# A change to a kernel

A Trainium2 kernel in raw Bass. Each change is traced through the code before it is run; then its result is given, and at the end why.

## The inputs

From the reference program:

~~~python
kernel_name = 'mk_early_fusion_d2_tok_img256_r4_790c99'
~~~

The reference program's inputs, by name, type and shape:

~~~text
x: float32 [64, 64, 64, 4]
txt: float32 [64, 32, 64]
L0_tok_W: float32 [128, 4]
L0_tok_b: float32 [128]
L0_attn_Win: float32 [64, 64]
L0_attn_bin_: float32 [64]
L0_attn_Wout: float32 [64, 64]
L0_attn_bout: float32 [64]
L0_attn_A: float32 [4, 64, 64]
L0_attn_Bm: float32 [4, 64, 64]
L0_attn_Cm: float32 [4, 64, 64]
L0_attn_Dm: float32 [4, 64, 64]
L0_ffn_gate_w: float32 [64, 16]
L0_ffn_gate_b: float32 [16]
L0_ffn_w1: float32 [16, 64, 128]
L0_ffn_b1: float32 [16, 128]
L0_ffn_w2: float32 [16, 128, 64]
L0_ffn_b2: float32 [16, 64]
L0_ffn_gamma: float32 [64]
L0_ffn_beta: float32 [64]
L1_attn_Wq: float32 [64, 512]
L1_attn_bq: float32 [512]
L1_attn_Wk: float32 [64, 512]
L1_attn_bk: float32 [512]
L1_attn_Wv: float32 [64, 512]
L1_attn_bv: float32 [512]
L1_attn_Wu: float32 [512, 64]
L1_attn_bu: float32 [64]
L1_ffn_U_i: float32 [64, 64]
L1_ffn_V_i: float32 [64, 64]
L1_ffn_b_i: float32 [64]
L1_ffn_U_f: float32 [64, 64]
L1_ffn_V_f: float32 [64, 64]
L1_ffn_b_f: float32 [64]
L1_ffn_U_c: float32 [64, 64]
L1_ffn_V_c: float32 [64, 64]
L1_ffn_b_c: float32 [64]
L1_ffn_U_o: float32 [64, 64]
L1_ffn_V_o: float32 [64, 64]
L1_ffn_b_o: float32 [64]
~~~

## The kernel

This version passes the check below. Parts that the changes do not touch are left out, as marked.

~~~python
from contextlib import ExitStack
import concourse.bass as bass
from concourse import mybir
F32 = mybir.dt.float32
F32R = mybir.dt.float32r
BF16 = mybir.dt.bfloat16
ALU = mybir.AluOpType
ACT = mybir.ActivationFunctionType
AX_X = mybir.AxisListType.X
def early_fusion(nc, x, txt, tok_W, tok_b, Win, bin_, Wout, bout, A, Bm, Cm, Dm,
                 gate_w, gate_b, w1, b1, w2, b2, gamma, beta,
                 Wq, bq, Wk, bk, Wv, bv, Wu, bu,
                 U_i, V_i, b_i, U_c, V_c, b_c, U_o, V_o, b_o, out):
    NB, TX, D, NF = x.shape
    TT = txt.shape[1]
    T = TX + TT
    NM = T // 2
    NK = NM // 2
    TOK = T * NB
    L = A.shape[0]
    HD = tok_W.shape[0]
    E, _, F = w1.shape
# ... lines 23 to 26 left out
    CH = 8
    NC = NM // CH
    KC = 4
    NJ = NK // KC
    QM = 4
    NQ = NM // QM
    RB = 32
    NR = T // RB
    GA = 16
    NG = NR * NB // GA
    WBW = T // 2 + T - 1
    assert NB == 64 and D == 64 and F == 128 and T % 4 == 0 and NK % KC == 0
    with ExitStack() as ctx:
        def sb(name, shape, dt=F32):
            return ctx.enter_context(nc.sbuf_tensor(name, shape, dt))
        def sem(name):
            return ctx.enter_context(nc.semaphore(name))
        H = sb("H", [128, NM, D])
        X = sb("X", [128, NM, D])
        UT = sb("UT", [128, NK, 2, D])
        UF = sb("UF", [128, NK, 128])
        Y1 = sb("Y1", [128, NM * D])
        Y2 = sb("Y2", [128, NM * D])
        XC = sb("XC", [128, NM * D])
        BIG = sb("BIG", [128, 32 * D * NF])
# ... lines 52 to 57 stand in the diff
        ii = sb("ii", [128, D], F32R)
        o128 = sb("o128", [128, 128])
        cD = sb("cD", [128, 1])
        mhalf = sb("mhalf", [128, 64])
        wtok = sb("wtok", [128, NF + 1])
        wm = sb("wm", [128, NF + 1])
        bds = sb("bds", [128, L + 2, 128])
        bdt = sb("bdt", [128, L + 2, 128])
        binr = sb("binr", [128, D])
        boutr = sb("boutr", [128, D])
        Am = sb("Am", [D, 2, L, D])
        Am2 = sb("Am2", [D, 2, L, D])
        Cs = sb("Cs", [D, L, D])
        Gk = sb("Gk", [D, L, T])
        BB = sb("BB", [D, L, 2, D])
        WB = sb("WB", [128, L, WBW + 1])
        scr = sb("scr", [128, 1])
        lnab = sb("lnab", [128, L, 2])
        Cx = sb("Cx", [128, T])
        st = sb("st", [128, 4, NM])
# ... lines 78 to 83 left out
        gs = sb("gs", [128, 8, NM])
# ... lines 85 to 87 left out
        bet = sb("bet", [128, D])
# ... lines 89 to 102 left out
        def S(name):
            if name not in sems:
                sems[name] = sem(name)
            return sems[name]
# ... lines 107 to 117 left out
        XF = XD[0:D + 1, :]
        CW = 1024
        bdf = [t[:, :, :].rearrange("p a c -> p (a c)") for t in (bds, bdt)]
        Xcen, Xsqr, Xnrm = [t.rearrange("p (m d) -> p m d", d=D) for t in (bdf[0][:, 0:512], bdf[1][:, 0:512], Y1[:, 2560:3072])]
        XFc = XF.rearrange("p (c k a t) -> p c k a t", c=NC, a=2, t=128)
        AO = XD
        XA = BIG[:, 2048:2048 + TOK]
        XAb = XA.rearrange("p (b t) -> p b t", t=T)
# ... lines 126 to 149 left out
        def ssm_scale(pool, l, j):
# ... lines 151 to 153 left out
            pool.tensor_tensor(st[:, 3, sj], st[:, 2, sj], mhalf[:, 0:KC * 2], ALU.pow).then_inc(S("s_r"), 1)
            pool.wait_ge(S("s_r"), n + 1)
            pool.tensor_tensor(ssm_cols(UT, j).rearrange("p (a d) -> p a d", d=D),
                               XC[:, j * 512:j * 512 + 512].rearrange("p (a d) -> p a d", d=D),
                               st[:, 3, sj].unsqueeze(2).to_broadcast([128, KC * 2, D]), ALU.mult).then_inc(S("s_un"), 1)
        def ssm_cols(t, j):
            return t[:, j * KC:(j + 1) * KC, :, :].rearrange("p k h d -> p (k h d)")
        def ln_dve(dve, p, src, ready, order=range(NC), between=None):
            def front(i, c):
# ... lines 163 to 165 left out
                dve.tensor_reduce(st[:, 0, sc], src[:, sc, :], AX_X, ALU.add).then_inc(S("ln_s"), 1)
                dve.wait_ge(S("ln_s"), n)
                dve.scalar_tensor_tensor(XC[:, c * 512:c * 512 + 512].rearrange("p (a d) -> p a d", d=D),
                                         st[:, 0, sc].unsqueeze(2).to_broadcast([128, CH, D]), -1.0 / D, src[:, sc, :],
                                         ALU.mult, ALU.add).then_inc(S("ln_c"), 1)
            def back(i, c):
# ... lines 172 to 174 left out
                dve.tensor_reduce(st[:, 2, sc], Y2[:, c * 512:c * 512 + 512].rearrange("p (a d) -> p a d", d=D),
                                  AX_X, ALU.add).then_inc(S("ln_v0"), 1)
                dve.wait_ge(S("ln_v0"), n)
                dve.tensor_scalar(st[:, 2, sc], st[:, 2, sc], 1.0 / D, EPS, ALU.mult, ALU.add).then_inc(S("ln_v"), 1)
# ... lines 179 to 185 left out
        def ln_act(act, p, order=range(NC), between=None):
            for i, c in enumerate(order):
                act.wait_ge(S("ln_c"), p * NC + i + 1)
# ... lines 189 to 191 left out
        def ln_pool(pool, p, dst, order=range(NC)):
            for i, c in enumerate(order):
# ... lines 194 to 196 left out
                pool.tensor_tensor(st[:, 3, sc], st[:, 2, sc], mhalf[:, 0:CH], ALU.pow).then_inc(S("ln_r"), 1)
                pool.wait_ge(S("ln_r"), n)
                pool.tensor_tensor(dst(c), XC[:, c * 512:c * 512 + 512].rearrange("p (a d) -> p a d", d=D),
                                   st[:, 3, sc].unsqueeze(2).to_broadcast([128, CH, D]), ALU.mult).then_inc(S("ln_o"), 1)
# ... lines 201 to 208 left out
        nsq = (T - 1).bit_length() - 1
# ... lines 210 to 219 left out
        def xs_pe(pe, lnp, after):
            for c in range(NC):
# ... lines 222 to 224 left out
                for k in range(4):
                    last = pe.transpose(PS[:, 4 + c % 2, k * 128:k * 128 + 128],
                                        X[:, c * CH + 2 * k:c * CH + 2 * k + 2, :].rearrange("p m d -> p (m d)"), ident[:, :])
# ... lines 228 to 249 left out
        GPART = ((0, 2 * CH), (2 * CH, NM))
# ... lines 251 to 263 left out
            JOBS.append(JOBS[-1] + un[3] // 4)
        LAGS = ((1, 2, 2), (2, 3, 4), (2, 3, 4))
        def due(x, us, k):
            return [u for u in us if u + LAGS[UNITS[u][0]][k] == x and (k < 2 or UNITS[u][6])]
        TAIL_DVE = {0: (2, 3), 1: (4, 5), 2: (6, 7), 3: (8, 9, 10), 4: (11, 12), 5: (13, 14)}
        TAIL_POOL = {2: ("pw0", "mu0", "ga"), 4: ("pw1", "mu1")}
        TAIL_ACT = {2: 0, 4: 1}
        EARLY = {46: ((0, 0),), 47: ((0, 1),), 91: ((4, 0),), 92: ((4, 1),), 93: ((5, 0),), 94: ((5, 1),)}
        NPR = NQ * E // 2
        AT = (3 * E - 1, NPR - 1)
        LS0 = 3 * E + 11
        XS = T // 3
        LS1 = NPR + 1
        NSLOT = LS1 + T - XS
        POOLX = NPR
        SB = [E * (j + 1) for j in range(NC)]
        LATER = dict(s0=-5, k0=-4, k1=-4, s1=2, k2=3, k3=3, k4=4, k5=4, sq0=4, k6=5, k7=5, pw0=5, mu0=6, ga=6, k8=8, k9=8, k10=9,
                     sq1=9, k11=10, k12=10, pw1=10, mu1=11, out=13, t0=14, t1=14, k13=14, k14=14)
        def settle_slot(j, p):
# ... lines 283 to 293 stand in the diff
        LAST_C = [LAST_O[-1] + 1, LAST_O[-1] + 2]
        def gate_pair(k):
            return (k + 1) % 2
        def in_unit(i, *parts):
            return [(c, p) for c in XU for p in parts if XU[c][p] == i]
        def settling(g, *parts):
            return [(j, p) for j in range(NC) for p in parts if settle_slot(j, p) == g and (j < NC - 1 or p in ("s0", "k0", "k1"))]
        def residual(g, *parts):
            return [(c, p) for c in range(NC) for p in parts if XB[c] is not None and XB[c] + (XALONE if XB[c] >= NPR else XLATER)[p] == g]
        def step_at(g):
            return g - LS0 if LS0 <= g < LS0 + XS else g - LS1 + XS if g >= LS1 else None
        def units_of(r):
            return [u for u in range(len(UNITS)) if min(UNITS[u][0], 1) == r]
        def begins(g):
            return g == 0 or g - 1 in AT
        def pair_ends(g):
            return g in AT or g == NPR - 1
        def shared(k):
            return 4 * k < XS
        def first_unit(G):
            return [un[1] for un in UNITS].index(G)
# ... lines 315 to 323 left out
        def spread_a(u, k):
            return stat_a(u, k).unsqueeze(3).to_broadcast([128, 2, UNITS[u][3], UNITS[u][4]])
        JR2 = JOBS[[un[0] for un in UNITS].index(2)]
# ... lines 327 to 343 left out
        def _(sp):
            sp.dma_start(wtok[:, 0:NF], tok_W).then_inc(S("ld_tok"), 16)
            sp.dma_start(wtok[:, NF:NF + 1], tok_b.rearrange("(p a) -> p a", a=1)).then_inc(S("ld_tok"), 16)
            xv = x.rearrange("b (m s) i f -> s b m (i f)", s=2)
            for c in XFOLD:
                for s in range(2):
                    sp.dma_start(Xr[64 * s:64 * s + 64, c * CH:(c + 1) * CH, :],
                                 xv[s, :, c * CH:(c + 1) * CH, :]).then_inc(S("ld_x%d" % c), 16)
            tv = txt.rearrange("b (m s) d -> s b m d", s=2)
            for s in range(2):
                sp.dma_start(H[64 * s:64 * s + 64, TX // 2:NM, :], tv[s]).then_inc(S("ld_txt"), 16)
            sp.wait_ge(S("bds0"), 1)
            for s in range(2):
                r = slice(64 * s, 64 * s + 64)
                sp.dma_start(bds[r, 0, r], Win).then_inc(S("ld_bd"), 16)
                sp.dma_start(bds[r, 1:L + 1, r], Dm.rearrange("l o i -> o l i")).then_inc(S("ld_bd"), 16)
                sp.dma_start(bds[r, L + 1, r], Wout).then_inc(S("ld_bd"), 16)
            sp.dma_start(binr[:, :], bin_.rearrange("(a n) -> a n", a=1).to_broadcast([128, D])).then_inc(S("ld_bd"), 16)
            sp.dma_start(boutr[:, :], bout.rearrange("(a n) -> a n", a=1).to_broadcast([128, D])).then_inc(S("ld_bd"), 16)
            for s in range(2):
                sp.dma_start(W1f[64 * s:64 * s + 64, :, :],
                             w1.rearrange("e h f -> h e f")).then_inc(S("ld_w1"), 16)
                sp.dma_start(GWs[64 * s:64 * s + 64, :], gate_w).then_inc(S("ld_w1"), 16)
            sp.dma_start(W10, w1[:, 0, :].rearrange("(a e) f -> a e f", a=1).to_broadcast([128, E, F])).then_inc(S("ld_w1"), 16)
            sp.dma_start(gw0[:, :], gate_w[0:1, :].to_broadcast([128, E])).then_inc(S("ld_w1"), 16)
            sp.dma_start(w2s[:, :, :], w2.rearrange("e f h -> f e h")).then_inc(S("ld_moe"), 16)
            sp.wait_ge(S("b2z"), 1)
            for m in range(CH):
                sp.dma_start(b2d[m:128:CH, m, :], b2).then_inc(S("ld_moe"), 16)
            for k in range(3):
                sp.dma_start(b3[:, k, :], (bq, bk, bv)[k].rearrange("(c p) -> p c", p=128), allow_slow_non_contiguous=True).then_inc(S("ld_at"), 16)
                sp.dma_start(W3s[:, k, :], (Wq, Wk, Wv)[k]).then_inc(S("ld_at"), 16)
            sp.dma_start(bus[0:D, 0:1], bu.rearrange("(p a) -> p a", a=1)).then_inc(S("ld_at"), 16)
            sp.dma_start(Wus[:, :, :], Wu.rearrange("(c p) o -> p c o", p=128)).then_inc(S("ld_at"), 16)
            for g, (u, v, b) in enumerate(((U_i, V_i, b_i), (U_c, V_c, b_c), (U_o, V_o, b_o))):
                sp.dma_start(U3[0:D, g, :], u).then_inc(S("ld_ls"), 16)
                sp.dma_start(U3[D:D + 1, g, :], b.rearrange("(a n) -> a n", a=1)).then_inc(S("ld_ls"), 16)
                for h in range(2):
                    sp.dma_start(V3[64 * h:64 * h + 64, g, :], v).then_inc(S("ld_ls"), 16)
            for t, v, n in ((gbr, gate_b, E), (gam, gamma, D), (bet, beta, D)):
                sp.dma_start(t[:, :], v.rearrange("(a n) -> a n", a=1).to_broadcast([128, n])).then_inc(S("ld_moe"), 16)
            sp.wait_ge(S("w1c"), 2)
            for h in range(2):
                sp.dma_start(W1f[64 * h:64 * h + 1, :, :], b1.rearrange("(a e) f -> a e f", a=1)).then_inc(S("ld_b1"), 16)
# ... lines 388 to 393 stand in the diff
                elif n >= NS:
                    sp.wait_ge(S("m_x"), n - NS + 1)
                q, p = n // (E // 2), n % (E // 2)
                for h in range(2):
                    sp.dma_start(GB[64 * h:64 * h + 64, n % NS, :],
                                 gd[q // 2, 2 * p + h:2 * p + h + 1, q % 2 * 512:q % 2 * 512 + 512].to_broadcast([64, 512])).then_inc(S("gb%d" % (n % NS)), 16)
            for n in range(NQ * E // 2):
                if n == 0:
# ... lines 402 to 407 stand in the diff
                if n == 2 * E:
# ... lines 409 to 418 stand in the diff
            done = {}
            def seq(ins, name):
                done[name] = done.get(name, 0) + 1
                ins.then_inc(S(name), 1)
                pool.wait_ge(S(name), done[name])
            seq(pool.memset(bds[:, :, :], 0.0), "bds0")
            seq(pool.memset(ident[:, :], 0.0), "id0")
            seq(pool.affine_select(out=ident[:, :], in_=ident[:, :], compare_op=ALU.not_equal, fill=1.0,
                               base=0, pattern=[[-1, 128]], channel_multiplier=1), "ident")
            seq(pool.memset(o128[:, :], 1.0 / HD), "cst")
            seq(pool.memset(cD[:, :], 1.0 / D), "cst")
            seq(pool.memset(mhalf[:, :], -0.5), "cst")
            seq(pool.memset(WB[:, :, :], 0.0), "cst")
            seq(pool.memset(lnab[:, :, 0], 1.0 / D), "cst")
            seq(pool.memset(lnab[:, :, 1], EPS), "cst")
            seq(pool.memset(lnab[:, L - 1, 0:1], (1.0 + EPS) / D), "cst")
# ... lines 435 to 440 stand in the diff
                    seq(pool.memset(zo[64 * h:64 * h + 1, k:k + 1], 1.0 * k), "zo")
            seq(pool.memset(mask[:, :], 0.0), "mask")
            seq(pool.memset(valid[:, :], 1.0), "mask")
            for h in range(NP):
                r = slice(RB * h, RB * h + RB)
                seq(pool.affine_select(out=mask[r, :], in_=mask[r, :], compare_op=ALU.is_gt, fill=NEG, base=0,
                                   pattern=[[-1, RB]], channel_multiplier=1), "mask")
                seq(pool.affine_select(out=valid[r, :], in_=valid[r, :], compare_op=ALU.is_gt, fill=0.0, base=0,
                                   pattern=[[0, 1]], channel_multiplier=1), "mask")
            seq(pool.memset(maskT[:, :, :], 0.0), "mask")
            for h in range(128 // RB):
                r = slice(RB * h, RB * h + RB)
                seq(pool.affine_select(out=maskT[r, :, :], in_=maskT[r, :, :], compare_op=ALU.is_gt, fill=NEG, base=0,
                                   pattern=[[0, NP], [1, RB]], channel_multiplier=-1), "mask")
            seq(pool.memset(bus[D:128, :], 0.0), "bus0")
# ... lines 456 to 461 stand in the diff
                seq(pool.tensor_scalar(t, t, f, None, ALU.mult), "wsc")
# ... lines 463 to 478 stand in the diff
                dst = (Ygam, Ynrm)[r]
                if part[0:2] == "sq":
                    pool.wait_ge(S("ln_c"), no)
                    pool.tensor_tensor(Ysqr[:, r, :, :], Ycen[:, r, :, :], Ycen[:, r, :, :], ALU.mult).then_inc(S("ln_q"), 1)
                elif part[0:2] == "pw":
                    pool.wait_ge(S("ln_v"), no)
                    pool.tensor_tensor(st[:, 3, ln_part(r)], st[:, 2, ln_part(r)], mhalf[:, 0:CH], ALU.pow).then_inc(S("ln_r"), 1)
                elif part[0:2] == "mu":
                    pool.wait_ge(S("ln_r"), no)
                    pool.tensor_tensor(dst, Ycen[:, r, :, :], st[:, 3, ln_part(r)].unsqueeze(2).to_broadcast([128, CH, D]),
                                       ALU.mult).then_inc(S("ln_o"), 1)
                else:
                    pool.wait_ge(S("ln_o"), no)
                    pool.tensor_tensor(dst, dst, gam[:, :].unsqueeze(1).to_broadcast([128, CH, D]), ALU.mult).then_inc(S("f_g"), 1)
            def normed(c, part):
                if part == "sq":
                    pool.wait_ge(S("x_c"), c + 1)
                    pool.tensor_tensor(Xsqr, Xcen, Xcen, ALU.mult).then_inc(S("x_q"), 1)
                elif part == "pw":
                    pool.wait_ge(S("x_v"), c + 1)
                    pool.tensor_tensor(st[:, 3, x_part()], st[:, 2, x_part()], mhalf[:, 0:CH], ALU.pow).then_inc(S("x_r"), 1)
                else:
# ... lines 501 to 503 left out
                    pool.tensor_tensor(Xnrm, Xcen, st[:, 3, x_part()].unsqueeze(2).to_broadcast([128, CH, D]), ALU.mult).then_inc(S("x_o"), 1)
# ... lines 505 to 509 left out
            def attend(us):
                for u in span_of(us):
# ... lines 512 to 514 left out
                    if UNITS[us[0]][0]:
                        for part in TAIL_POOL.get(u - us[0], ()):
                            settle(NC - 1, part)
                        for c, part in in_unit(u - us[0], "pw", "mu"):
                            normed(c, part)
            ahead = POOLX
            for g in range(NSLOT):
                if begins(g) and g:
                    pool.wait_ge(S("a_z"), JOBS[units_of(AT.index(g - 1))[-1] + 1])
                if g >= POOLX and g < NPR:
                    end = min(a for a in AT[1:] + (NPR - 1,) if a >= g)
# ... lines 526 to 528 left out
                for c, part in residual(g, "pw", "mu"):
                    if part == "pw" or c not in (4, 5):
# ... lines 531 to 533 left out
                if g in AT:
                    attend(units_of(AT.index(g)))
        @block.scalar
        def _(act):
# ... lines 538 to 547 left out
            for i, c in enumerate(XFOLD):
                act.wait_ge(S("ld_x%d" % c), 32)
                act.activation(H[:, c * CH:(c + 1) * CH, :].rearrange("p m d -> p (m d)"), xcol(c, 0), ACT.Identity,
# ... lines 551 to 559 left out
            with act.Fori(0, L) as l:
# ... lines 561 to 601 left out
            def relu(n, part):
# ... lines 603 to 609 left out
                elif part == 1:
# ... lines 611 to 652 left out
            def squares(j, r):
                act.wait_ge(S("ln_c"), ln_no(j, r))
# ... lines 655 to 676 left out
            def attend(us):
                for x in span_of(us):
# ... lines 679 to 695 left out
                    for c, part in in_unit(x - 1 - us[0], "sq"):
# ... lines 697 to 700 left out
                    for c, part in in_unit(x - us[0], "c0"):
# ... lines 702 to 705 left out
            def tanh_gates(t):
# ... lines 707 to 710 left out
                else:
                    act.activation(Tb[:, t % 2, 0:2 * HN], PS[:, 2 + gate_pair(k), 2 * HN * s:2 * HN * (s + 1)], ACT.Tanh).then_inc(S("l_t"), 1)
                    act.wait_ge(S("l_vo"), t - XS + 1)
# ... lines 714 to 718 left out
            for g in range(NSLOT):
# ... lines 720 to 722 left out
                early = g < NPR and g % (E // 2) == 2 and g >= E // 2 and (g // (E // 2)) * (E // 2) - 1 not in AT
                if early:
                    product_out(g // (E // 2) - 1)
                n = g - 1 if g - 1 < NPR and not begins(g) else None
# ... lines 727 to 736 left out
                for c, part in residual(g, "c0", "sq"):
                    if part == "c0":
# ... lines 739 to 748 left out
                if pair_ends(g) and g < NPR:
# ... lines 750 to 754 left out
                if t in LAST_C:
                    last_out(LAST_C.index(t))
                if g in AT:
                    act.wait_ge(S("gdw"), 16 * NC)
                    (attend0, attend)[AT.index(g)](units_of(AT.index(g)))
        @block.vector
        def _(dve):
# ... lines 762 to 768 left out
            def krylov(i):
                m = 1 << i
                nm = min(m, T - m)
# ... lines 772 to 776 left out
            for i, c in enumerate(XFOLD):
                dve.wait_ge(S("tok0"), i + 1)
                hc = H[:, c * CH:(c + 1) * CH, :].rearrange("p m d -> p (m d)")
                for f in range(1, NF):
                    if f > 1:
                        dve.wait_ge(S("tokf"), (NF - 1) * i + f - 1)
                    dve.scalar_tensor_tensor(hc, xcol(c, f), wm[:, f:f + 1], hc, ALU.mult, ALU.add).then_inc(S("tokf"), 1)
                krylov(i)
            def ready(c):
                if c in XFOLD:
                    dve.wait_ge(S("tokf"), (NF - 1) * (XFOLD.index(c) + 1))
                else:
                    dve.wait_ge(S("ld_txt"), 32)
            ln_dve(dve, 0, H, ready, FOLD, lambda i: krylov(i + len(XFOLD)) if i + len(XFOLD) <= nsq else None)
            dve.wait_ge(S("p_w"), 1)
            dve.wait_ge(S("cst"), 8)
            pw = PS[:, 3, 0:L * T].rearrange("p (l t) -> p l t", l=L)
            dve.tensor_copy(WB[0:64, :, T // 2:T // 2 + T - 1], pw[0:64, :, 0:T - 1]).then_inc(S("p_wb"), 1)
            dve.tensor_copy(WB[64:128, :, T:T + T // 2 - 1], pw[64:128, :, 0:T // 2 - 1]).then_inc(S("p_wb"), 1)
# ... lines 796 to 798 left out
            dve.wait_ge(S("ld_bd"), 16 * 8)
            for j in range(NJ):
                dve.wait_ge(S("w_mm"), j + 1)
                dve.tensor_tensor(ssm_cols(UT, j).rearrange("p (a d) -> p a d", d=D),
                                  PS[:, j % 3, :].rearrange("p (a d) -> p a d", d=D),
                                  binr[:, :].unsqueeze(1).to_broadcast([128, KC * 2, D]), ALU.add).then_inc(S("w_u"), 1)
            with dve.Fori(0, L) as l:
                dve.wait_ge(S("s_cps"), l + 1)
                dve.tensor_copy(Cx[:, :], PS[:, 6, 0:T]).then_inc(S("s_cc"), 1)
                def back(j):
# ... lines 809 to 811 left out
                    dve.tensor_reduce(st[:, 2, sj], Y2[:, j * 512:j * 512 + 512].rearrange("p (a d) -> p a d", d=D),
                                      AX_X, ALU.add).then_inc(S("s_v0"), 1)
                    dve.wait_ge(S("s_v0"), n)
                    dve.tensor_scalar(st[:, 2, sj], st[:, 2, sj], lnab[:, bass.ds(l, 1), 0], lnab[:, bass.ds(l, 1), 1],
                                      ALU.mult, ALU.add).then_inc(S("s_v"), 1)
                for j in range(NJ):
# ... lines 818 to 826 left out
                    dve.tensor_reduce(st[:, 0, sj], y3, AX_X, ALU.add).then_inc(S("s_s"), 1)
                    dve.wait_ge(S("s_s"), n)
                    dve.scalar_tensor_tensor(XC[:, j * 512:j * 512 + 512].rearrange("p (a d) -> p a d", d=D),
                                             st[:, 0, sj].unsqueeze(2).to_broadcast([128, KC * 2, D]), -1.0 / D, y3,
                                             ALU.mult, ALU.add).then_inc(S("s_c"), 1)
                back(NJ - 1)
            dve.wait_ge(S("hb"), 1)
            for j in range(NJ):
                dve.wait_ge(S("o_mm"), j + 1)
                hv = view_km(H)[:, j * KC:(j + 1) * KC, :, :]
                dve.tensor_tensor(hv, PS[:, j % 3, :].rearrange("p (k h d) -> p k h d", h=2, d=D), hv, ALU.add).then_inc(S("o_h"), 1)
            ln_dve(dve, 1, H, lambda c: dve.wait_ge(S("o_h"), 2 * (c % (NC // 2)) + 2))
            def gate(p, k):
                a, b = GPART[p]
                n = b - a
                def tile(i):
                    return Y1[:, NM * E * i:NM * E * (i + 1)].rearrange("p (m e) -> p m e", e=E)[:, a:b, :]
                def stat(i):
                    return gs[:, i, a:b]
                def spread(i):
                    return stat(i).unsqueeze(2).to_broadcast([128, n, E])
                LG, SC, K1, K2 = tile(0), tile(1), tile(2), tile(3)
                revb = rev[:, :].unsqueeze(1).to_broadcast([128, n, E])
# ... lines 850 to 852 left out
                elif k == GEXP:
# ... lines 854 to 856 left out
                if k == 0:
                    op = dve.tensor_tensor(LG.rearrange("p (q r) e -> p q r e", r=2), lps,
                                           gbr[:, :].unsqueeze(1).unsqueeze(1).to_broadcast([128, n // 2, 2, E]), ALU.add)
                elif k in (1, 7):
                    op = dve.tensor_reduce(stat(k // 7), LG, AX_X, ALU.max)
                elif k in (2, 8):
                    op = dve.tensor_tensor(SC, LG, spread(k // 8), ALU.is_equal)
                elif k in (3, 9):
                    op = dve.tensor_tensor(SC, SC, revb, ALU.mult)
                elif k in (4, 10):
                    op = dve.tensor_reduce(stat(2), SC, AX_X, ALU.max)
                elif k in (5, 11):
                    op = dve.tensor_tensor(K1 if k == 5 else K2, revb, spread(2), ALU.is_equal)
                elif k == 6:
                    op = dve.scalar_tensor_tensor(LG, K1, -3e38, LG, ALU.mult, ALU.add)
                elif k == 12:
                    op = dve.tensor_tensor(stat(3), stat(1), stat(0), ALU.subtract)
                elif k == 13:
                    op = dve.tensor_scalar(stat(5), stat(4), 1.0, None, ALU.add)
                elif k == 14:
                    op = dve.reciprocal(stat(6), stat(5))
                elif k == 15:
                    op = dve.tensor_tensor(stat(7), stat(4), stat(6), ALU.mult)
                elif k < 18:
# ... lines 881 to 887 left out
            def weights():
# ... lines 889 to 896 left out
                for k in range(2):
                    t = slice(0, 2) if k == 0 else slice(2, 3)
                    n = (2 - k) * NP
                    dve.tensor_tensor(W3T[:, t, :, :].rearrange("p a c d -> p (a c) d"), PS[:, 6 + k, 0:n * D].rearrange("p (c d) -> p c d", d=D),
                                      s3[:, 2 * NP * k:2 * NP * k + n].unsqueeze(2).to_broadcast([128, n, D]), ALU.add).then_inc(S("W3T"), 1)
# ... lines 902 to 906 left out
                    dve.wait_ge(S("rev"), E)
                if c >= 2:
                    for k in range((0, 6, 13, 17)[c - 2], (6, 13, 17, GOPS)[c - 2]):
                        gate(0, k)
            xs_dve(dve, first_gates)
            gate(1, 0)
            def settle(j, k):
                def step(*ks):
                    return k in ks
                if step(0, 1, 2, 3):
                    q, odd = k // 2, k % 2
                    ps = PS[:, 7, :].rearrange("p (m a d) -> p m a d", a=2, d=D)[:, :, odd, :]
                    y = Ysum[:, q * QM:(q + 1) * QM, :]
                    if odd:
                        dve.wait_ge(S("mo_y"), 4 * j + k)
                        dve.tensor_tensor(y, ps, y, ALU.add).then_inc(S("mo_y"), 1)
                    else:
                        dve.wait_ge(S("mo_tp"), 2 * j + q + 1)
# ... lines 925 to 930 stand in the diff
                r = 0 if k < 8 else 1
                src = H[:, bass.ds(j * CH, CH), :] if r else Ysum
                if step(4, 9):
                    if not r:
                        dve.wait_ge(S("mo_y"), 4 * j + 4)
                    dve.tensor_reduce(st[:, 0, ln_part(r)], src, AX_X, ALU.add).then_inc(S("ln_s"), 1)
                if step(5, 10):
                    dve.wait_ge(S("ln_s"), ln_no(j, r))
                    dve.scalar_tensor_tensor(Ycen[:, r, :, :], st[:, 0, ln_part(r)].unsqueeze(2).to_broadcast([128, CH, D]), -1.0 / D,
                                             src, ALU.mult, ALU.add).then_inc(S("ln_c"), 1)
                if step(6, 11):
                    dve.wait_ge(S("ln_q"), ln_no(j, r))
                    dve.tensor_reduce(st[:, 2, ln_part(r)], Ysqr[:, r, :, :], AX_X, ALU.add).then_inc(S("ln_v0"), 1)
                if step(7, 12):
                    dve.wait_ge(S("ln_v0"), ln_no(j, r))
                    dve.tensor_scalar(st[:, 2, ln_part(r)], st[:, 2, ln_part(r)], 1.0 / D, EPS, ALU.mult, ALU.add).then_inc(S("ln_v"), 1)
                if step(13, 14):
                    a = k - 13
# ... lines 949 to 952 left out
            def weigh(n):
# ... lines 954 to 957 left out
                dve.tensor_tensor(Rb[:, n % 4, :], XD[:, q * 512:(q + 1) * 512], GB[:, n % NS, :], ALU.mult).then_inc(S("m_x"), 1)
            def bias_in(c):
                dve.wait_ge(S("b2x"), c + 1)
                xc = X[:, c * CH:(c + 1) * CH, :]
# ... lines 962 to 983 left out
            def masked(u):
# ... lines 985 to 987 left out
                dve.tensor_tensor(Pb[u % 3].rearrange("p a (q c) -> p (a q) c", q=4), PS[:, 0:2, :].rearrange("p a (q c) -> p (a q) c", q=4),
                                  maskT[:, :, :].rearrange("p h i -> p (h i)").unsqueeze(1).to_broadcast([128, 8, 128]), ALU.add).then_inc(S("st_ev"), 1)
# ... lines 990 to 1012 left out
                    if x - 2 in us:
                        z_out(x - 2, 0)
                    if x in us:
                        less_max(x)
                    if x - 2 in us:
                        z_out(x - 2, 2)
                    if x - 1 in us:
                        keys_out(x - 1)
                    if x in us and x:
                        total(x)
            def attend(us):
                for x in span_of(us):
                    if x - 1 in us:
                        total(x - 1)
                    if x in us:
                        less_max(x)
                    for u in due(x, us, 0):
                        keys_out(u)
                    for u in due(x, us, 1):
# ... lines 1032 to 1038 stand in the diff
                ps = PS[:, x_bank(c), :].rearrange("p (m a d) -> p m a d", a=2, d=D)
                hc = H[:, q * QM:(q + 1) * QM, :]
                if a == 0:
                    dve.wait_ge(S("ao_tp"), q + 1)
                else:
                    dve.wait_ge(S("a_h"), 2 * q + 1)
                dve.tensor_tensor(hc, ps[:, :, a, :], hc, ALU.add).then_inc(S("a_h"), 1)
            def norm(c, k):
                h = H[:, c * CH:(c + 1) * CH, :]
                if k == 0:
                    dve.wait_ge(S("a_h"), 4 * c + 4)
                    dve.tensor_reduce(st[:, 0, x_part()], h, AX_X, ALU.add).then_inc(S("x_s"), 1)
                if k == 1:
                    dve.wait_ge(S("x_s"), c + 1)
                    if c:
                        dve.wait_ge(S("x_o"), c)
                    dve.scalar_tensor_tensor(Xcen, st[:, 0, x_part()].unsqueeze(2).to_broadcast([128, CH, D]), -1.0 / D, h,
                                             ALU.mult, ALU.add).then_inc(S("x_c"), 1)
                if k == 2:
                    dve.wait_ge(S("x_q"), c + 1)
                    dve.tensor_reduce(st[:, 2, x_part()], Xsqr, AX_X, ALU.add).then_inc(S("x_v0"), 1)
                if k == 4:
                    dve.wait_ge(S("x_r"), c + 1)
                    dve.wait_ge(S("x_tp"), c)
                    dve.tensor_tensor(Xnrm, Xcen, st[:, 3, x_part()].unsqueeze(2).to_broadcast([128, CH, D]), ALU.mult).then_inc(S("x_o"), 1)
                if k == 3:
                    dve.wait_ge(S("x_v0"), c + 1)
                    dve.tensor_scalar(st[:, 2, x_part()], st[:, 2, x_part()], 1.0 / D, EPS, ALU.mult, ALU.add).then_inc(S("x_v"), 1)
# ... lines 1067 to 1073 left out
                dve.wait_ge(S("l_a"), t + 1)
                if t == 0:
                    dve.tensor_scalar(Cb[:, 1, :], Cb[:, 0, :], 0.5, None, ALU.mult).then_inc(S("l_c"), 1)
                else:
                    dve.wait_ge(S("l_hc"), t)
                    dve.scalar_tensor_tensor(Cb[:, 1, :], Cb[:, 0, :], 0.5, HC, ALU.mult, ALU.add).then_inc(S("l_c"), 1)
            def hidden(t):
                tb = Tb[:, t % 2, :]
                if t % 4 == 0 and t:
                    dve.wait_ge(S("l_tp"), t // 4)
                dve.wait_ge(S("l_tc"), t + 1)
                dve.scalar_tensor_tensor(HB[:, t % 4, :], tb[:, 2 * HN:G3], 1.0, TC, ALU.add, ALU.mult).then_inc(S("l_h"), 1)
                dve.wait_ge(S("l_h"), t + 1)
                dve.scalar_tensor_tensor(HC, HB[:, t % 4, :], 0.5, Cb[:, 1, :], ALU.mult, ALU.mult).then_inc(S("l_hc"), 1)
            def output(k):
                dve.wait_ge(S("l_tp"), k + 1)
                m = slice(2 * k, 2 * k + 2)
                dve.scalar_tensor_tensor(X[:, m, :], PS[:, 4 + k % 2, 0:2 * D].rearrange("p (m d) -> p m d", d=D), 0.5,
                                         H[:, m, :], ALU.mult, ALU.add).then_inc(S("l_out"), 1)
# ... lines 1093 to 1101 stand in the diff
                    copy_x(c)
            FIRST = ((1, 2), (3, 4), (5, 6), (7, 8), (9, 10), (11, 12), (), (13, 14, 15), (16, 17), (18,))
            dve.wait_ge(S("mask"), 3 + 2 * NP + 128 // RB)
            ahead = 0
            for g in range(NSLOT):
                t = step_at(g)
                if begins(g) and g:
                    dve.wait_ge(S("a_z"), JOBS[units_of(AT.index(g - 1))[-1] + 1])
                if begins(g) and g < NPR:
                    if g == 0:
                        weigh(0)
                        weigh(1)
                    ahead = g + 2
                if t is not None:
                    cell(t)
                if ahead <= g + 2 < NPR and not (g in AT or g + 1 in AT):
                    weigh(g + 2)
                if t is not None:
                    hidden(t)
                    if t % 4 == 1 and t > 4 and not begins(g - 1):
                        output(t // 4 - 1)
                if g == 0:
                    bias_in(0)
                    bias_in(1)
                if g < len(FIRST):
                    for k in FIRST[g]:
                        gate(1, k)
# ... lines 1129 to 1137 stand in the diff
                        continue
                    residual_part(c, part)
                for j, part in settling(g, *["k%d" % k for k in range(15)]):
                    settle(j, int(part[1:]))
                if g in AT:
                    if t is not None:
                        output(t // 4)
                    dve.wait_ge(S("gdw"), 16 * NC)
                    (attend0, attend)[AT.index(g)](units_of(AT.index(g)))
            output(T // 4 - 1)
        @block.tensor
        def _(pe):
            pe.wait_ge(S("cst"), 1)
            pe.wait_ge(S("ld_tok"), 32)
            pe.matmul(PS[:, 0, 0:NF + 1], o128[:, :], wtok[:, :], start=True, stop=True).then_inc(S("p_wmps"), 1)
            pe.wait_ge(S("ident"), 1)
            pe.wait_ge(S("ld_a"), 64)
            for l in range(L):
# ... lines 1156 to 1161 left out
            for i in range(nsq + 1):
                m = 1 << i
                nm = min(m, T - m)
# ... lines 1165 to 1178 left out
            for l in range(L):
                last = pe.matmul(PS[:, 3, l * T:l * T + T], BB[:, l, :, :].rearrange("p a b -> p (a b)"), Gk[:, l, :], start=True, stop=True)
            last.then_inc(S("p_w"), 1)
            pe.wait_ge(S("ld_bd"), 16 * 8)
# ... lines 1183 to 1186 left out
            xk = halves(X)
# ... lines 1188 to 1201 left out
            def toeplitz(l, j):
                pe.wait_ge(S("s_uf"), l * NJ + j + 1)
                for tt in range(2 * KC * j, 2 * KC * (j + 1)):
                    o = T // 2 - 1 - tt
                    r = slice(64 * (tt % 2), 64 * (tt % 2) + 64)
                    mm = pe.matmul(PS[r, 6, 0:T], UF[:, tt // 2, r],
                                   WB[:, l, o:o + T], start=(tt < 2), stop=(tt >= T // 2 - 2))
# ... lines 1209 to 1216 left out
            def spread(j):
                c = Cx[:, :].rearrange("p (h k s) -> p s k h", h=2, s=2)
                for s in range(2):
                    r = slice(64 * s, 64 * s + 64)
                    mm = pe.matmul(PS[r, j % 3, :].rearrange("p (k h d) -> p k h d", h=2, d=D), ii[:, :].bitcast(F32),
                                   c[:, s, j * KC:(j + 1) * KC, :].unsqueeze(3).to_broadcast([128, KC, 2, D]), start=False, stop=True)
# ... lines 1223 to 1350 left out
                if x_bank(c) == 0:
                    return pe.matmul(dst, src, ident[:, :], start=True, stop=True)
                return pe.transpose(dst, src, ident[:, :])
            def att_out(c, h):
                q = 2 * c + h
                pe.wait_ge(S("o_ev"), 4 * (c // 2) + 4 + (c // 2 == NR - 1))
                borrow(("a_h", 2 * q + 2))
                for k in range(QM):
                    m = q * QM + k
                    mm = turn_block(c, k, AO[:, m * 128:(m + 1) * 128])
                mm.then_inc(S("ao_tp"), 1)
            def turn_x(c):
                pe.wait_ge(S("x_o"), c + 1)
                borrow(("x_f", c + 1), ("x_g", c + 1))
                for k in range(4):
                    mm = turn_block(c, k, Xnrm[:, 2 * k:2 * k + 2, :].rearrange("p m d -> p (m d)"))
                mm.then_inc(S("x_tp"), 1)
            def gates_x(k, gs):
# ... lines 1369 to 1375 stand in the diff
                        pe.wait_ge(S("l_t"), 4 * (k - 1))
                        pe.wait_ge(S("l_out"), k - 1)
                        if not shared(k - 2):
                            pe.wait_ge(S("l_to"), 4 * (k - 1) - XS)
                xt = XF[:, 4 * NB * k:4 * NB * (k + 1)].rearrange("p (s h b) -> p s h b", h=2, b=HN)
                for g in gs:
                    if shared(k):
                        dst = PS[:, 4 + k % 2, 0:4 * G3].rearrange("p (s g b) -> p s g b", g=3, b=HN)[:, :, g, :]
                    elif g < 2:
                        dst = PS[:, 2 + gate_pair(k), 0:8 * HN].rearrange("p (s g b) -> p s g b", g=2, b=HN)[:, :, g, :]
                    else:
                        dst = PS[:, 6 + gate_pair(k), 0:4 * HN].rearrange("p (s b) -> p s b", b=HN)
                    first = g == 0 or (g == 2 and not shared(k))
                    for h in range(2):
                        mm = pe.matmul(dst[64 * h:64 * h + 64], U3[:, g, :], xt[:, :, h, :], start=first, stop=(k == 0), skip_group_check=True)
                if k == 0 and 2 in gs:
                    mm.then_inc(S("l_vg"), 1)
            def gates_h(t):
                s, k = t % 4, t // 4
                pe.wait_ge(S("l_h"), t)
                for g in range(3):
# ... lines 1397 to 1405 left out
                    elif g == 2:
# ... lines 1407 to 1426 left out
            def up(n):
                p = n % (E // 2)
                if n < POOLX:
                    pe.wait_ge(S("m_x"), n + 1)
# ... lines 1431 to 1452 left out
            def score(u):
# ... lines 1454 to 1471 left out
                for a in range(2):
                    mm = pe.matmul(scores(UNITS[u])[:, a, :, RB * r:RB * r + RB], identb[:, :],
                                   mask[:, :].unsqueeze(1).to_broadcast([128, n, RB]), start=False, stop=True)
# ... lines 1475 to 1504 left out
            def gather(u, k0):
# ... lines 1506 to 1509 left out
                for k in ks:
                    q = JOBS[u] + k
                    n0, n1 = z_done(q if q >= JR2 else max(0, q - 1))
                    if q >= JR2 or q % 2 == 0:
                        pe.wait_ge(S("z_ev0"), n0)
                    if q == JR2 or q < JR2 and q % 2:
                        pe.wait_ge(S("z_ev1"), n1)
# ... lines 1517 to 1575 left out
            def attend(us):
                nU, nO, nX = 2 * UNITS[us[0]][1] + 4, UNITS[us[0]][1], us[0]
                for x in span_of(us):
# ... lines 1579 to 1606 left out
                    for c, part in in_unit(x - us[0], "ao0", "ao1", "turn"):
                        pe.wait_ge(S("u_ev0"), nU)
                        pe.wait_ge(S("xt_ev"), nX)
                        if part == "turn":
# ... lines 1611 to 1617 left out
            for g in range(NSLOT):
                t = step_at(g)
                if begins(g) and g:
                    U = units_of(AT.index(g - 1))[-1] + 1
# ... lines 1622 to 1626 left out
                if t:
                    gates_h(t)
                    if t == XS:
# ... lines 1630 to 1633 left out
                    if t in LAST_O:
                        last_project(LAST_O.index(t))
                if g < NPR and g not in (AT[0] + 1, AT[0] + 2):
# ... lines 1637 to 1641 left out
                if 2 <= g < NPR and not begins(g) and not begins(g - 1):
                    down(g - 2)
                if t is not None and t % 4 >= 2 and 4 * (t // 4 + 1) < T and step_at(g + 4 - t % 4) is not None:
# ... lines 1645 to 1654 left out
                for c, part in residual(g, "ao0", "ao1", "turn"):
                    if part == "turn":
# ... lines 1657 to 1664 left out
                if g >= LS1 and t < T - 1 and t not in LAST_O and not residual(g, "ao0", "ao1", "turn"):
                    n = (256, 448, 176, 272)[t % 4] + (160 if residual(g, "n0", "n1", "n2", "mu") else 0)
                    b = 0 if t <= LAST_C[-1] + 1 else 1
                    pe.matmul(PS[:, b, 0:n], W1f[:, 0, :], w2s[:, 0:8, :].rearrange("p e d -> p (e d)")[:, 0:n], start=True, stop=True)
                for G, half in EARLY.get(g, ()):
                    if G == 4 and half == 0:
                        pe.wait_ge(S("l_t"), XS)
                        pe.wait_ge(S("l_out"), XS // 4 - 1)
# ... lines 1673 to 1681 left out
                elif g == AT[1]:
# ... lines 1683 to 1686 left out
                if g in AT:
# ... lines 1688 to 1691 left out
                    (attend0, attend)[AT.index(g)](units_of(AT.index(g)))
            out_tp(T // 4 - 1)
# ... lines 1694 to 1717 left out
~~~

## The check

Each version is built for the chip and then run in the instruction-level simulator with its race detector on. The run must end, and the outputs must be finite and agree with the reference within bounds. A version can fail by a data race, a semaphore race, a deadlock, NaN or inf, wrong values, a read of memory that it has not written, or a refusal by the build. The simulator fills memory that was never written with NaN and refuses most reads of bytes that still belong to an earlier tile. The race detector takes semaphore waits and drains, with what follows from them, as order. Queue order serves between TensorE's matmuls and transposes, except in the row-tile case below; on another engine it does not order a compute instruction's write after an earlier compute instruction's read, whatever the distance. It also counts as data races, when nothing orders them, two engines on one PSUM bank and 32-partition quadrant, reads included; two matmuls from different row tiles of one tiling mode into one bank and quadrant; and two Pool instructions in which different Q7 cores both read or both write the same 16 partitions, the cores being counted from each operand's start partition. A wait on an engine's compute instruction covers its earlier compute instructions. Most reads of SBUF or PSUM bytes last written under another tensor's name are refused, padding included.

## Change 1, to the kernel above

~~~diff
--- before.py
+++ after.py
@@ -52,6 +52,7 @@
         XD = sb("XD", [128, TOK])
         EX = sb("EX", [128, 4096])
         LS = sb("LS", [128, 448])
+        one = sb("one", [D + 1, 128])
         P2 = sb("P2", [128, 1024])
         ident = sb("ident", [128, 128])
         identb = sb("identb", [128, 128], BF16)
@@ -283,11 +284,11 @@
             if j in (1, 4) and p in ("out", "t0", "t1", "k13", "k14"):
                 return SB[j] + LATER[p] - 1
             return SB[j] + LATER[p] + (7 if j == 2 and p not in ("s0", "k0", "k1") else 0)
-        XB = (3 * E + 2, 3 * E + 13, None, None, NPR + 14, NPR + 34)
-        XALONE = dict(ao0=0, r0=0, q0=1, ao1=4, r1=4, q1=5, n0=6, n1=7, sq=8, n2=9, n3=9, pw=9, ones=10, mu=11, turn=12, c0=12, c1=12)
-        XLATER = dict(ao0=0, ao1=1, r0=0, q0=0, r1=1, q1=1, n0=2, n1=2, ones=3, sq=3, n2=4, n3=4, pw=4, mu=5, turn=7, c0=7, c1=7)
-        XU = {2: dict(ao0=11, r0=11, q0=11, ao1=12, r1=12, q1=12, n0=13, n1=14, sq=14, n2=15, n3=15, pw=15, mu=15, ones=17, turn=19, c0=19, c1=19),
-              3: dict(ao0=16, r0=16, q0=16, ao1=20, r1=20, q1=20, n0=20, n1=21, sq=21, n2=22, n3=22, pw=22, mu=22, ones=23, turn=24, c0=24, c1=24)}
+        XB = (3 * E + 2, 3 * E + 13, None, None, NPR + 14, NPR + 30)
+        XALONE = dict(ao0=0, r0=0, q0=1, ao1=4, r1=4, q1=5, n0=6, n1=7, sq=8, n2=9, n3=9, pw=9, mu=11, turn=12, c0=12, c1=12)
+        XLATER = dict(ao0=0, ao1=1, r0=0, q0=0, r1=1, q1=1, n0=2, n1=2, sq=3, n2=4, n3=4, pw=4, mu=5, turn=7, c0=7, c1=7)
+        XU = {2: dict(ao0=11, r0=11, q0=11, ao1=12, r1=12, q1=12, n0=13, n1=14, sq=14, n2=15, n3=15, pw=15, mu=15, turn=19, c0=19, c1=19),
+              3: dict(ao0=16, r0=16, q0=16, ao1=20, r1=20, q1=20, n0=20, n1=21, sq=21, n2=22, n3=22, pw=22, mu=22, turn=24, c0=24, c1=24)}
         def x_bank(c):
             return 0 if XB[c] is not None and XB[c] >= NPR else 7
         LAST_O = [XS + 1 + 2 * c for c in range(NP)]
@@ -388,6 +389,13 @@
             def gates_write(c):
                 sp.wait_ge(S("g_t"), c + 1)
                 sp.dma_start(gd[c, :, :].rearrange("e t -> (e t)").rearrange("(p t) -> p t", p=128), GT[:, c, :]).then_inc(S("gdw"), 16)
+            def ones(c):
+                sp.wait_ge(S("one"), 1)
+                sp.wait_ge(S("ao_tp"), 2 * c + 2)
+                sp.dma_start(XF[D:D + 1, c * CW:(c + 1) * CW].rearrange("p (a c) -> p a c", c=128),
+                             one[D:D + 1, :].unsqueeze(1).to_broadcast([1, CW // 128, 128])).then_inc(S("ones"), 16)
+            ONES = [XB[c] + XLATER["ao1"] + 6 for c in range(2)]
+            LAST_ONES = {XS // 4 - 1: (2, 3), (XB[4] + 8 - LS1 + XS) // 4: (4,), (XB[5] + 8 - LS1 + XS) // 4: (5,)}
             def gates_spread(n):
                 if n >= NS + POOLX:
                     sp.wait_ge(S("m_xp"), n - NS - POOLX + 1)
@@ -402,6 +410,8 @@
                     gates_write(0)
                     gates_write(1)
                     sp.wait_ge(S("gdw"), 32)
+                if n in ONES:
+                    ones(ONES.index(n))
                 if n == 22:
                     for c in range(2, NC):
                         gates_write(c)
@@ -409,10 +419,13 @@
                     sp.wait_ge(S("gdw"), 16 * NC)
                 gates_spread(n)
             ov = out.rearrange("b (m s) d -> s b m d", s=2)
-            with sp.Fori(0, T // 4) as i:
+            for i in range(T // 4):
+                if i in LAST_ONES:
+                    for c in LAST_ONES[i]:
+                        ones(c)
                 sp.wait_ge(S("l_out"), i + 1)
                 for h in range(2):
-                    sp.dma_start(ov[h, :, bass.ds(2 * i, 2), :], X[64 * h:64 * h + 64, bass.ds(2 * i, 2), :]).then_inc(S("st"), 16)
+                    sp.dma_start(ov[h, :, 2 * i:2 * i + 2, :], X[64 * h:64 * h + 64, 2 * i:2 * i + 2, :]).then_inc(S("st"), 16)
             sp.wait_ge(S("st"), 16 * 2 * (T // 4))
         @block.gpsimd
         def _(pool):
@@ -435,6 +448,7 @@
             seq(pool.memset(lnab[:, L - 1, 1:2], EPS * EPS), "cst")
             seq(pool.tensor_copy(identb[:, :], ident[:, :]), "identb")
             seq(pool.memset(b2d, 0.0), "b2z")
+            seq(pool.memset(one[D:D + 1, :], 1.0), "one")
             for k in range(2):
                 seq(pool.memset(zo[:, k:k + 1], 1.0 - k), "zo")
                 for h in range(2):
@@ -456,6 +470,9 @@
             for e in range(E):
                 seq(pool.memset(rev[:, e:e + 1], float(E - e)), "rev")
             ln_pool(pool, 0, lambda c: halves(X)[:, c % (NC // 2) * CH:(c % (NC // 2) + 1) * CH, c // (NC // 2), :], order=FOLD)
+            pool.wait_ge(S("ln_c"), NC)
+            pool.wait_ge(S("ld_bd"), 16 * 8)
+            pool.tensor_tensor(H[:, :, :], H[:, :, :], boutr[:, :].unsqueeze(1).to_broadcast([128, NM, D]), ALU.add).then_inc(S("hb"), 1)
             pool.wait_ge(S("ld_at"), 16 * 8)
             pool.wait_ge(S("ld_ls"), 16 * 12)
             for t, f in ((b3[:, :, :], 1.0 / D), (U3[:, 0:3:2, :], 0.5), (V3[:, 0:3:2, :], 0.25), (V3[:, 1, :], 0.5)):
@@ -463,16 +480,16 @@
             pool.wait_ge(S("ld_w1"), 16 * 6)
             seq(pool.tensor_tensor(W1f[:, :, :], W1f[:, :, :], W10, ALU.subtract), "w1c")
             seq(pool.tensor_tensor(GWs[:, :], GWs[:, :], gw0[:, :], ALU.subtract), "w1c")
-            pool.wait_ge(S("ln_c"), NC)
-            pool.wait_ge(S("ld_bd"), 16 * 8)
-            pool.tensor_tensor(H[:, :, :], H[:, :, :], boutr[:, :].unsqueeze(1).to_broadcast([128, NM, D]), ALU.add).then_inc(S("hb"), 1)
             with pool.Fori(0, L) as l:
                 for j in range(NJ):
                     ssm_scale(pool, l, j)
             ln_pool(pool, 1, lambda c: X[:, c * CH:(c + 1) * CH, :])
             pool.wait_ge(S("ln_c"), 2 * NC)
             pool.wait_ge(S("ld_moe"), 16 * 12)
-            pool.tensor_tensor(H[:, :, :], H[:, :, :], bet[:, :].unsqueeze(1).to_broadcast([128, NM, D]), ALU.add).then_inc(S("hb"), 1)
+            for c in range(NC):
+                pool.wait_ge(S("m_x"), E + c)
+                hc = H[:, c * CH:(c + 1) * CH, :]
+                pool.tensor_tensor(hc, hc, bet[:, :].unsqueeze(1).to_broadcast([128, CH, D]), ALU.add).then_inc(S("hb"), 1)
             def settle(j, part):
                 r = int(part[-1]) if part != "ga" else 0
                 no = ln_no(j, r)
@@ -925,6 +942,7 @@
                         dve.tensor_tensor(y, ps, X[:, bass.ds(j * CH + q * QM, QM), :], ALU.add).then_inc(S("mo_y"), 1)
                 if step(8):
                     dve.wait_ge(S("f_g"), j + 1)
+                    dve.wait_ge(S("hb"), j + 2)
                     h = H[:, bass.ds(j * CH, CH), :]
                     dve.tensor_tensor(h, h, Ygam, ALU.add).then_inc(S("f_h"), 1)
                     dve.wait_ge(S("f_h"), j + 1)
@@ -1032,7 +1050,7 @@
                         z_out(u, 0)
                     for k in TAIL_DVE.get(x - 1 - us[0], ()):
                         settle(NC - 1, k)
-                    for c, part in in_unit(x - 1 - us[0], "r0", "q0", "r1", "q1", "n0", "n1", "ones", "n2", "n3", "c1"):
+                    for c, part in in_unit(x - 1 - us[0], "r0", "q0", "r1", "q1", "n0", "n1", "n2", "n3", "c1"):
                         residual_part(c, part)
             def att_residual(c, h, a):
                 q = 2 * c + h
@@ -1093,9 +1111,6 @@
             def residual_part(c, part):
                 if part[0] in "rq":
                     att_residual(c, int(part[1]), "rq".index(part[0]))
-                elif part == "ones":
-                    dve.wait_ge(S("ao_tp"), 2 * c + 2)
-                    dve.memset(XF[D:D + 1, c * CW:(c + 1) * CW], 1.0).then_inc(S("ones"), 1)
                 elif part[0] == "n":
                     norm(c, int(part[1]))
                 else:
@@ -1129,9 +1144,8 @@
                 if 12 <= g < 16:
                     bias_in(g - 10)
                 if g == 15:
-                    dve.wait_ge(S("hb"), 2)
                     dve.wait_ge(S("b2a"), NC)
-                for c, part in residual(g, "r0", "q0", "r1", "q1", "n0", "n1", "ones", "n2", "n3", "mu", "c1"):
+                for c, part in residual(g, "r0", "q0", "r1", "q1", "n0", "n1", "n2", "n3", "mu", "c1"):
                     if part == "mu":
                         if c in (4, 5):
                             norm(c, 4)
@@ -1369,7 +1383,7 @@
                 if 0 in gs:
                     pe.wait_ge(S("x_f"), k // 4 + 1)
                     pe.wait_ge(S("x_g"), k // 4 + 1)
-                    pe.wait_ge(S("ones"), k // 4 + 1)
+                    pe.wait_ge(S("ones"), 16 * (k // 4 + 1))
                     if 4 * k == XS + 4:
                         pe.wait_ge(S("o_ev"), NG - 1)
                     if k >= 2:
~~~

### Trace

1. Hunks in order.
- New tensor `one` [65,128] fp32, 512 bytes per partition.
- `XB[5]` goes from NPR+34 to NPR+30, and the "ones" parts leave all three slot tables.
- SP gains `ones(c)`, a DMA from `one` row 64 into XF row 64. It waits `one` and `ao_tp` and adds 16 to `ones`. `ONES` and `LAST_ONES` place it.
- The output `Fori` becomes a Python loop.
- Pool gains a memset of `one`. The boutr add on H moves ahead of the weight scaling. The bet add is cut into NC chunks behind `m_x`.
- DVE `settle` step 8 waits `hb` >= j+2. The `hb` 2 wait at g 15 and the DVE memset of the ones row go.
- PE waits `ones` >= 16*(k//4+1).

2. Numbers. `XB` has six entries, so NC=6, NM=48, T=96, NQ=12. EARLY slots 46/47 fit E=16. Then NPR=96, AT=(47,95), LS0=59, XS=32, LS1=97, NSLOT=161. XB=(50,61,None,None,110,126).

3. Tensor `one`: is it written under its name before it is read? `seq(pool.memset(one[D:D + 1, :], 1.0), "one")` writes partition 64, and SP does `sp.wait_ge(S("one"), 1)`. The source [1,8,128] with a zero step matches the destination view [1,8,128]. It is fp32 to fp32 from SP, with no cast, and only the source repeats. Legal. The space total cannot be formed, and the growth is 512 bytes.

4. The moved boutr add reads and writes all of H. The first LN's readers are covered by `ln_c` >= NC and boutr by `ld_bd` >= 128. DVE still waits `hb` 1 before `o_h`. Only Pool increments `hb`, and the next `hb` increment lies past `ln_c` 2*NC, which depends on DVE passing that wait. Closed.

5. The bet chunks: chunk c waits `m_x` >= 16+c. `weigh(n)` gives m_x = n+1 at slot n-2, so c=0 is released at g=13 and c=5 (m_x 21) at g=18. Chunk j leaves hb at j+2.
- Step 8 for j=0 runs at g=24 and waits hb 2. For j=5 it is in TAIL_DVE and waits hb 7, which is reached. Each settle touches exactly chunk j of H.
- Could DVE stall before feeding Pool? Its first need of Pool in the loop is `f_g` at SB[0]+8=24, after weigh(20) at g=18. No cycle.
- The second LN's reads of H are covered by `ln_c` 2*NC. `att_residual` on chunk 0 begins at g=50, after step 8 for j=0 at 24 on the same DVE. For chunk 5 it is at g>=126, far later. The removed wait at g=15 has its replacement in step 8.

6. XF row 64: who else touches columns c*1024 onward? AO is the same XD. PE's turns read it and raise `ao_tp`. `ones(c)` waits `ao_tp` >= 2c+2, which covers both halves. DVE's `weigh` and the AO writes precede those PE reads. `copy_x` fills the x rows after `x_tp`, and its lines are left out. Ordered so far as printed.

7. Does SP block something PE needs? ONES = [50+1+6, 61+7] = [57, 68]. At n=57 SP waits ao_tp 2, raised at PE slot 51, which needs weigh only up to about 53, spread earlier. At n=68 ao_tp 4 comes at slot 62. No cycle.
In the output loop, i=6 needs l_out 7, given by output(6) at t=29, g=88. Then i=7 issues ones(2) and ones(3), waiting ao_tp 6 and 8 inside attend at AT[1]. output(7) comes at t=33, g=98. PE passes the attend without needing `ones` as far as printed.
c=4: i=(110+8-65)//4=13. c=5: i=(126+8-65)//4=17. l_out 13 comes at t=53, g=118, and ao_tp 10 at 110+4=114. l_out 17 comes at t=69, g=134, and ao_tp 12 at 130. The consumers gates_x(16) and (20) are at g=127 and 143. No deadlock.

8. The `ones` semaphore: a DMA raises it through up to 16 engines that finish apart. The Trainium skill's DMA page says two in-flight DMAs on one semaphore let a wait for the first pass early. Which waits have a later DMA possibly in flight?
- Wait 16 (k=0) is near slot 58. ones(1) needs ao_tp 4, which PE issues at 62, after that wait. Ordered.
- Wait 32 (k=4, t=14, g=73) is before ao_tp 8 and even ao_tp 6, both in the attend at 95. Ordered.
- Wait 64 (k=12, t=46, g=111) is before PE's ao1 of c=4 at slot 114. Ordered.
- Wait 80 (k=16, t=62, g=127) is before ao1 of c=5 at 130. Ordered. Wait 96 is the total.

9. Wait 48 (k=8) remains. Regular gates_x(8) would fall at t=30, g=89, but `step_at(91)` is None, so it is not issued there. It needs `x_f` >= 3, whose c0/c1 parts are at unit 19 of the second attend. Its exact place is in left-out lines, but banks 2, 3, 6 and 7 serve attention then, which points past the attend. Unit 20 already holds ao1 of c=3, raising ao_tp to 8. SP can therefore have both
`for c in LAST_ONES[i]: ones(c)`
DMAs in flight, with no completion wait between them. From 32, the value 48 can be made of some of ones(2)'s increments and some of ones(3)'s. PE then reads row 64 of chunk 2 with nothing guaranteeing that ones(2) landed. Issuing on one SP queue gives no completion order by that page.

10. Could another wait cover it? `x_f` and `x_g` say nothing of the SP DMA, and no wait on `ones` other than this one is printed. The other shared DMA semaphores in print are waited at totals (`ld_bd` 128, `ld_at` 128, `gdw` 32 before the rest), and GB slots have a semaphore each. So this partial wait is of a new kind.

11. `XB[5]`=126: chunk 4 ends at 110+12=122, before 126, so x_part, Xcen and bank 0 do not overlap. The turn at 138 precedes 143. The filler matmuls skip the ao and turn slots and use bank 1 there. The output loop keeps its indices.

12. Weighing: the hb rework, placement and deadlock questions close. One fault stands: PE's wait for 48 on `ones` can be met by increments of two unordered DMAs. The forecast is a semaphore race, with a pass possible if the left-out place of gates_x(8) precedes ao_tp 8 or the detector counts a queue's DMAs as ordered.

Verdict before the run: it fails with a semaphore race (chance of passing: 36 in 100).

### Result

The version failed with a semaphore race.

~~~text
SemaphoreRace: PE (I-8663) waits for semaphore $126 ones >= 48, which can be met by SP (I-440) (incremented it to 48) and also by SP (I-443) (incremented it to 64): on hardware the wait may pass after either.
~~~

## Trying a fix

Step 9 found it: PE's wait is `gates_x(8)`, I-440 is ones(2), reaching 48, and I-443 is ones(3), reaching 64. The repair must order each `ones` DMA behind its predecessor's landing; a wait inside `ones(c)` does so for every chunk without more semaphores.

~~~diff
--- before.py
+++ after.py
@@ -392,4 +392,6 @@
             def ones(c):
                 sp.wait_ge(S("one"), 1)
+                if c:
+                    sp.wait_ge(S("ones"), 16 * c)
                 sp.wait_ge(S("ao_tp"), 2 * c + 2)
                 sp.dma_start(XF[D:D + 1, c * CW:(c + 1) * CW].rearrange("p (a c) -> p a c", c=128),
~~~

ones(3) is now issued only after SP has seen 48, so its increments are ordered after those that PE's wait counts. SP waits only for its own earlier DMAs, already issued in chunk order, so no cycle arises; counts and space are unchanged. The remaining risk is a second fault behind the first, perhaps in left-out accesses to XD row 64 or to H around the split bet add, neither of which the printed lines suggest. Chance of passing: 86 in 100.

The patched version passed the check.

The pass confirms the cause and the added wait for this check; the patched version was not run on a chip. The patch cures the fault: ones(3) cannot be issued until ones(2) has landed. It gives up the overlap of those two DMAs. The try's "must" was too strict: keeping ones(3) behind PE's wait, or a semaphore for each chunk, would also have served. For the other chunks the order of step 8 already implied the wait, in part by slots that left-out lines decide; the pass does not test that order, since the patch adds the wait there too.

## Why change 1 failed

When a wait counts DMAs' increments that no other wait covers, an increment that it does not count must be ordered after that wait or after the increments it counts. The message shows the breach; the Trainium skill's DMA page agrees that one queue gives no completion order. By that page the printed [1,8,128] patterns use 8 engines, so each DMA adds 8 without data, and a chip is exposed. Before, `dve.memset` raised `ones` by 1 from one engine.

The trace in hindsight. The forecast was right, and step 9 decided it. Step 8 rightly cleared the waits for 16, 32, 64 and 80 by the slots of the later `ao_tp` values.

Step 9 placed `gates_x(8)` past the attend partly by a guess from left-out lines, and step 8's "near slot 58" for k=0 rested on them too. The result settles the open doubt of step 12: the checker found no order that keeps the second DMA behind PE's wait or behind the first DMA's increments, and it does not take the increments of these two DMAs on one queue as ordered. The patched version's pass clears the `hb` rework, the DMA placement and the deadlock questions for the check.

To carry over. When several DMAs raise one semaphore, as here in place of memsets, check for each partial wait whether a later DMA on the same semaphore can be issued before that wait passes and before the counted DMAs have landed. Queue order between the two DMAs does not help.
